# A change to a kernel

A Trainium2 kernel in Tile. Each change is traced through the code before it is run; then its result is given, and at the end why.

## The inputs

From the reference program:

~~~python
kernel_name = 'mk_gnn_preln_d2_gnn_r8_21e7b8'
~~~

The reference program's inputs, by name, type and shape:

~~~text
x: float32 [12500, 256]
src: int32 [200000]
dst: int32 [200000]
edge_weight: float32 [200000]
edge_weight1: float32 [200000, 1]
L0_gnn_weight: float32 [256, 256]
L1_gnn_Wq: float32 [256, 256]
L1_gnn_bq: float32 [256]
L1_gnn_Wk: float32 [256, 256]
L1_gnn_bk: float32 [256]
L1_gnn_Wv: float32 [256, 256]
L1_gnn_bv: float32 [256]
L1_gnn_Wo: float32 [256, 256]
L1_gnn_bo: float32 [256]
~~~

## The kernel

This version passes the check below.

~~~python
from contextlib import ExitStack
import concourse.bass as bass
from concourse import mybir
from concourse.masks import make_identity
F32 = mybir.dt.float32
I32 = mybir.dt.int32
U8 = mybir.dt.uint8
I16 = mybir.dt.int16
ALU = mybir.AluOpType
AF = mybir.ActivationFunctionType
AX = mybir.AxisListType
PSUM = bass.MemoryType.PSUM
DRAM = bass.MemoryType.DRAM
N, E, D, H, DH = 12500, 200000, 256, 8, 32
P = 128
G = 512
W = G // P
NG = (E + G - 1) // G
NBLK = (NG + P - 1) // P
TAIL = E - (NG - 1) * G
NCH = 3
NB = 8
LAG = NB + 3
PRE = 3
ZC = 20
C2 = 4
PRE0, MSB = 2, 6
SB = 4
SMT = ((-1, 0), (1, 1), (1, 2), (2, 2), (3, 0), (3, 0), (3, 2), (3, 2), (3, 2), (4, 0))
def chain(g, w):
    if g < C2:
        return 1 + w % 2
    return (g * W + w) % NCH
def OHT_ACT(g):
    return g % 2 == 0
NBT = (NG + NB - 1) // NB
NP, NJ, CB, CJ = 125, 100, 2, 4
NEG = -3.0e38
EPS = 1e-5
SW = 125
SCALE = float(DH) ** -0.5
def blk(g):
    return g // P, g % P
class Gnn:
    def __init__(self, tc, ins, out):
        self.tc, self.nc, self.i, self.out = tc, tc.nc, ins, out
    def consts(self, cp):
        nc = self.nc
        self.ident = cp.tile([P, P], F32, name="ident")
        make_identity(nc, self.ident)
        it = cp.tile([P, P], I32, name="it")
        nc.gpsimd.iota(it, pattern=[[1, P]], base=0, channel_multiplier=0)
        self.iof = cp.tile([P, P], F32, name="iof")
        nc.vector.tensor_copy(self.iof, it)
        ic = cp.tile([P, 1], I32, name="ic")
        nc.gpsimd.iota(ic, pattern=[[1, 1]], base=0, channel_multiplier=1)
        self.pcol = cp.tile([P, 1], F32, name="pcol")
        nc.vector.tensor_copy(self.pcol, ic)
        self.npcol = cp.tile([P, 1], F32, name="npcol")
        nc.vector.tensor_scalar(self.npcol, self.pcol, -1.0, None, op0=ALU.mult)
        self.trash = cp.tile([P, 1], F32, name="trash")
        nc.vector.tensor_scalar(self.trash, self.pcol, float(N), None, op0=ALU.add)
        self.lower = cp.tile([P, P], F32, name="lower")
        nc.vector.tensor_scalar(self.lower, self.iof, self.pcol, None, op0=ALU.is_lt)
        nb = NB * H
        self.selg = cp.tile([nb, NB], F32, name="selg")
        self.selh = cp.tile([nb, H], F32, name="selh")
        nc.vector.tensor_reduce(self.selg, self.ident[:nb, :nb].rearrange("p (g h) -> p g h", h=H), op=ALU.add, axis=AX.X)
        nc.vector.tensor_reduce(self.selh, self.ident[:nb, :nb].rearrange("p (g h) -> p h g", h=H), op=ALU.add, axis=AX.X)
        self.eps = cp.tile([P, 1], F32, name="eps")
        nc.vector.memset(self.eps, EPS)
    def load_group_rows(self, t, v, b, pad):
        nc = self.nc
        if b < NBLK - 1:
            nc.sync.dma_start(t, v[b * P * G:(b + 1) * P * G].rearrange("(p e) -> p e", e=G))
            return
        r = NG - 1 - b * P
        s = b * P * G
        nc.vector.memset(t, 0.0 if t.dtype == F32 else 0)
        nc.sync.dma_start(t[:r], v[s:s + r * G].rearrange("(p e) -> p e", e=G))
        nc.sync.dma_start(t[r:r + 1, :TAIL], v[s + r * G:E][None, :])
        if pad:
            nc.sync.dma_start(t[r:r + 1, TAIL:, None],
                              bass.AP(tensor=v.tensor, offset=v.offset + E - 1, ap=[[1, 1], [0, G - TAIL], [1, 1]]))
    def cols(self, rows, ng, outs):
        nc = self.nc
        pc = self.tp.tile([P, W, P], F32, name="tps")
        for w in range(W):
            nc.tensor.transpose(pc[:, w, :ng], rows[:ng, w * P:(w + 1) * P], self.ident[:ng, :ng])
        for o in outs:
            nc.scalar.copy(o[:, :ng, :].rearrange("p g w -> p w g"), pc[:, :, :ng])
    def prep_a(self, b):
        nc, cp, wp = self.nc, self.kp, self.wp
        ng = min(P, NG - b * P)
        di = wp.tile([P, G], I32, name="di", bufs=1)
        self.load_group_rows(di, self.i["dst"], b, True)
        ei = wp.tile([P, G], F32, name="ei", bufs=1)
        self.load_group_rows(ei, self.i["edge_weight"], b, False)
        si = wp.tile([P, G], I32, name="si", bufs=1)
        self.load_group_rows(si, self.i["src"], b, True)
        sh = wp.tile([P, G], I16, name="sh", bufs=1)
        nc.vector.tensor_copy(sh, si)
        nc.sync.dma_start(self.SR[b * P:b * P + ng], sh[:ng])
        df = self.k0.tile([P, G], F32, name=f"df{b}")
        nc.vector.tensor_copy(df, di)
        self.df[b] = df
        gb = cp.tile([P, 4], F32, name=f"gb{b}")
        nc.vector.tensor_scalar(gb[:, 0:1], df[:, 0:1], float(N - P), None, op0=ALU.min)
        nc.vector.tensor_copy(gb[:, 1:2], df[:, 0:1])
        nc.vector.tensor_copy(gb[:, 2:3], df[:, G - 1:G])
        nc.vector.tensor_scalar(gb[:, 3:4], df[:, 0:1], 1.0, None, op0=ALU.add)
        gi = cp.tile([P, 4], I32, name=f"gi{b}")
        nc.vector.tensor_copy(gi, gb)
        self.gb[b], self.gi[b] = gb, gi
        l0 = self.k0.tile([P, G], F32, name=f"l0{b}")
        nc.vector.tensor_scalar(l0, df, gb[:, 0:1], None, op0=ALU.subtract)
        self.l0r[b] = l0
        sf = wp.tile([P, G], F32, name="sf", bufs=1)
        nc.vector.tensor_copy(sf, si)
        c = [self.k0.tile([P, P, W], F32, name=f"c{k}{b}") for k in range(3)]
        ci = cp.tile([P, P, W], I32, name=f"ci{b}")
        self.cols(sf, ng, [c[0], ci])
        self.cols(l0, ng, [c[1]])
        self.cols(ei, ng, [c[2]])
        self.csf[b], self.cl0[b], self.cew[b], self.csi[b] = c[0], c[1], c[2], ci
    def layernorm_relu(self, xt, h, r=P):
        nc, wp = self.nc, self.wp
        st = wp.tile([P, 6], F32, name="st")
        nc.vector.bn_stats(st[:r], xt[:r])
        mv = wp.tile([P, 2], F32, name="mv")
        nc.vector.bn_aggr(mv[:r], st[:r])
        sd = wp.tile([P, 2], F32, name="sd")
        nc.scalar.activation(sd[:r, 0:1], mv[:r, 1:2], AF.Sqrt, bias=self.eps[:r])
        nc.vector.reciprocal(sd[:r, 0:1], sd[:r, 0:1])
        nc.vector.scalar_tensor_tensor(sd[:r, 1:2], mv[:r, 0:1], -1.0, sd[:r, 0:1], op0=ALU.mult, op1=ALU.mult)
        nc.scalar.activation(h[:r], xt[:r], AF.Relu, bias=sd[:r, 1:2], scale=sd[:r, 0:1])
    def load_l0(self, g):
        nc, wp = self.nc, self.wp
        b, p = blk(g)
        v = nc.sync.value_load(self.gi[b][p:p + 1, 0:1], min_val=0, max_val=N - P)
        xt = wp.tile([P, D], F32, name="xt", bufs=PRE0 + 2)
        nc.sync.dma_start(xt, self.i["x"][bass.ds(v, P), :])
        sr = wp.tile([P, W, P], I16, name="sr", bufs=PRE0 + 2)
        nc.sync.dma_start(sr.rearrange("p w e -> p (w e)"),
                          bass.AP(tensor=self.SR.tensor, offset=self.SR.offset + g * G, ap=[[0, P], [1, G]]))
        self.ld[g] = xt, sr
    def group_l0(self, g):
        nc, wp = self.nc, self.wp
        b, p = blk(g)
        xt, sr = self.ld.pop(g)
        h = wp.tile([P, D], F32, name="h")
        self.layernorm_relu(xt, h)
        pt = self.tp.tile([P, 2, P], F32, name="pt", bufs=1)
        for k in range(2):
            nc.tensor.transpose(pt[:, k], h[:, k * P:(k + 1) * P], self.ident)
        ht = wp.tile([P, 2, P], F32, name="ht")
        nc.scalar.copy(ht, pt)
        ph = self.tp.tile([P, D], F32, name="ph", bufs=1)
        for k in range(2):
            nc.tensor.matmul(ph, ht[:, k], self.w0[:, k], start=(k == 0), stop=(k == 1))
        hw = wp.tile([P, D], F32, name="hw")
        nc.scalar.copy(hw, ph)
        S = wp.tile([P, W, P], F32, name="S")
        nc.vector.tensor_tensor(S, sr, self.csf[b][:, p, :, None].to_broadcast([P, W, P]), op=ALU.is_equal)
        oh = wp.tile([P, W, P], F32, name="oh")
        cnt = wp.tile([P, W], F32, name="cnt")
        scr = wp.tile([P, P], F32, name="scr")
        for w in range(W):
            nc.vector.tensor_scalar(oh[:, w], self.iof, self.cl0[b][:, p, w:w + 1], self.cew[b][:, p, w:w + 1],
                                    op0=ALU.is_equal, op1=ALU.mult)
            nc.vector.scalar_tensor_tensor(scr, S[:, w], 1.0, self.lower, op0=ALU.mult, op1=ALU.mult,
                                           accum_out=cnt[:, w:w + 1])
        tr = wp.tile([P, W], F32, name="tr")
        nc.vector.tensor_scalar(tr, cnt, 0.0, self.trash, op0=ALU.is_gt, op1=ALU.mult)
        idx = wp.tile([P, W], I32, name="idx", bufs=MSB)
        nc.vector.tensor_tensor(idx, tr, self.csf[b][:, p], op=ALU.max)
        pct = self.tp.tile([P, W, P], F32, name="pct", bufs=2)
        for w in range(W):
            nc.tensor.matmul(pct[:, w], oh[:, w], S[:, w], start=True, stop=True)
        ct = wp.tile([P, W, P], F32, name="ct")
        nc.scalar.copy(ct, pct)
        ms = wp.tile([P, W, D], F32, name="ms", bufs=MSB)
        for a in range(W // 2):
            pm = self.tp.tile([P, 2, D], F32, name="pm", bufs=2)
            for c in range(2):
                nc.tensor.matmul(pm[:, c], ct[:, 2 * a + c], hw, start=True, stop=True)
            nc.scalar.copy(ms[:, 2 * a:2 * a + 2], pm)
        for w in range(W):
            t = self.A[chain(g, w)]
            nc.gpsimd.indirect_dma_start(
                out=t, out_offset=bass.IndirectOffsetOnAxis(ap=idx[:, w:w + 1], axis=0),
                in_=ms[:, w], in_offset=None, compute_op=ALU.add)
    def init_table(self, k, eng):
        nc = self.nc
        t = self.A[k]
        tv = t[:N].rearrange("(p a) d -> p (a d)", p=NP)
        xv = self.i["x"].rearrange("(p a) d -> p (a d)", p=NP)
        n = NJ // ZC * D
        for j in range(ZC):
            s = slice(j * n, (j + 1) * n)
            yield lambda s=s: eng.dma_start(tv[:, s], self.z[:NP, :n] if k else xv[:, s])
        yield lambda: eng.dma_start(t[N:], self.zrow)
    def zero_agg(self, z, eng):
        w = D + H
        q, m = divmod(N + P, P)
        nz = z.shape[1] // w
        av = self.AG[:P * q].rearrange("(p j) d -> p (j d)", p=P)
        for j in range(0, q, nz):
            n = min(nz, q - j)
            yield lambda j=j, n=n: eng.dma_start(av[:, j * w:(j + n) * w], z[:, :n * w])
        yield lambda: eng.dma_start(self.AG[P * q:], z[:m, :w])
    def prep_b(self):
        nc, cp, wp = self.nc, self.kp, self.wp
        self.wt = {}
        for n in ("q", "k", "v", "o"):
            raw = wp.tile([P, 2, D], F32, name="wraw", bufs=1)
            nc.sync.dma_start(raw, self.i["L1_gnn_W" + n].rearrange("(a p) i -> p a i", p=P))
            pw = self.tp.tile([P, 2, D], F32, name="pm", bufs=2)
            for k in range(2):
                for a in range(2):
                    nc.tensor.transpose(pw[:, k, a * P:(a + 1) * P], raw[:, a, k * P:(k + 1) * P], self.ident)
            self.wt[n] = pw
            if n in "kv":
                if n == "k":
                    self.wkv = self.wk.tile([P, 2, 2 * D], F32, name="wkv", bufs=1)
                o = self.wkv[:, :, (n == "v") * D:(n == "v") * D + D]
            else:
                t = (cp if n == "o" else self.wk).tile([P, 2, D], F32, name="wt" + n, bufs=1)
                self.wt[n] = t
                o = t
            nc.scalar.copy(o, pw)
        self.bias = self.wk.tile([P, 4, D], F32, name="bias", bufs=1)
        for k, n in enumerate(("k", "v", "q", "o")):
            v = self.i["L1_gnn_b" + n]
            nc.sync.dma_start(self.bias[:, k], bass.AP(tensor=v.tensor, offset=v.offset, ap=[[0, P], [1, D]]))
    def rows(self, t, c, n):
        return t[:N].rearrange("(p j) d -> p j d", p=NP)[:, c * n:(c + 1) * n]
    def project(self):
        nc, wp, tp = self.nc, self.wp, self.tp
        X, KV, Q, HT = {}, {}, {}, {}
        def head(i):
            c, j = divmod(i, CB)
            if j == 0:
                a = [wp.tile([NP, CB, D], F32, name=f"a{k}") for k in range(NCH)]
                for k in range(NCH):
                    nc.sync.dma_start(a[k], self.rows(self.A[k], c, CB))
                x1 = X[c] = wp.tile([NP, CB, D], F32, name="x1")
                nc.vector.tensor_add(x1, a[1], a[2])
                nc.vector.tensor_add(x1, x1, a[0])
                xb = wp.tile([NP, CB, D], F32, name="xb")
                nc.gpsimd.tensor_add(xb, x1, self.bias[:NP, 3][:, None, :].to_broadcast([NP, CB, D]))
                nc.gpsimd.dma_start(self.rows(self.x1b, c, CB), xb)
                KV[c] = wp.tile([NP, CB, 2 * D], F32, name="kvo")
                Q[c] = wp.tile([NP, CB, D], F32, name="qo")
            h = wp.tile([P, D], F32, name="h", bufs=4)
            self.layernorm_relu(X[c][:, j], h, NP)
            pt = tp.tile([P, 2, P], F32, name="pt", bufs=2)
            for k in range(2):
                nc.tensor.transpose(pt[:, k, :NP], h[:NP, k * P:(k + 1) * P], self.ident[:NP, :NP])
            ht = HT[i] = wp.tile([P, 2, P], F32, name="ht", bufs=3)
            nc.scalar.copy(ht[:, :, :NP], pt[:, :, :NP])
        def tail(i):
            c, j = divmod(i, CB)
            ht = HT.pop(i)
            pkv = tp.tile([P, 2 * D], F32, name="pkv", bufs=2)
            pq = tp.tile([P, D], F32, name="pq", bufs=2)
            for k in range(2):
                nc.tensor.matmul(pkv[:NP], ht[:, k, :NP], self.wkv[:, k], start=(k == 0), stop=(k == 1))
            for k in range(2):
                nc.tensor.matmul(pq[:NP], ht[:, k, :NP], self.wt["q"][:, k], start=(k == 0), stop=(k == 1))
            nc.vector.tensor_add(KV[c][:, j], pkv[:NP], self.bias[:NP, 0:2].rearrange("p a d -> p (a d)"))
            nc.vector.tensor_add(Q[c][:, j], pq[:NP], self.bias[:NP, 2])
            if j == CB - 1:
                nc.scalar.dma_start(self.rows(self.KV, c, CB), KV.pop(c))
                nc.sync.dma_start(self.rows(self.Q, c, CB), Q.pop(c))
        with self.tc.manual_schedule(engines={mybir.EngineType.PE}):
            for i in range(NJ + 1):
                if i < NJ:
                    head(i)
                if i > 0:
                    tail(i - 1)
    def load_prev_rows(self, t, v, b):
        nc = self.nc
        o = b * P * G
        if b == 0:
            nc.sync.dma_start(t[0:1, 0:1], v[0:1][None, :])
            nc.sync.dma_start(t[0:1, 1:], v[0:G - 1][None, :])
            nc.sync.dma_start(t[1:], v[G - 1:P * G - 1].rearrange("(p e) -> p e", e=G))
        elif b < NBLK - 1:
            nc.sync.dma_start(t, v[o - 1:o - 1 + P * G].rearrange("(p e) -> p e", e=G))
        else:
            r = NG - 1 - b * P
            nc.vector.memset(t, 0)
            nc.sync.dma_start(t[:r], v[o - 1:o - 1 + r * G].rearrange("(p e) -> p e", e=G))
            nc.sync.dma_start(t[r:r + 1, :TAIL + 1], v[o - 1 + r * G:E][None, :])
            nc.sync.dma_start(t[r:r + 1, TAIL + 1:, None],
                              bass.AP(tensor=v.tensor, offset=v.offset + E - 1,
                                      ap=[[1, 1], [0, G - TAIL - 1], [1, 1]]))
    def prep_s(self, b):
        nc, wp = self.nc, self.wp
        ng = min(P, NG - b * P)
        df, gb = self.df[b], self.gb[b]
        base, last = gb[:, 1:2], gb[:, 2:3]
        pi = wp.tile([P, G], I32, name="pi", bufs=1)
        self.load_prev_rows(pi, self.i["dst"], b)
        pf = wp.tile([P, G], F32, name="pf", bufs=1)
        nc.vector.tensor_copy(pf, pi)
        ne = wp.tile([P, 1], F32, name="ne")
        nc.vector.tensor_tensor(ne, base, last, op=ALU.not_equal)
        isl = wp.tile([P, G], F32, name="isl", bufs=1)
        nc.vector.tensor_scalar(isl, df, last, ne, op0=ALU.is_equal, op1=ALU.mult)
        sl = wp.tile([P, G], F32, name="sl", bufs=1)
        nc.vector.tensor_scalar(sl, df, base, None, op0=ALU.subtract)
        bad = wp.tile([P, G], F32, name="bad", bufs=1)
        nc.vector.scalar_tensor_tensor(bad, sl, float(P - 2), isl, op0=ALU.is_gt, op1=ALU.is_gt)
        t = wp.tile([P, G], F32, name="t", bufs=1)
        nc.vector.scalar_tensor_tensor(t, sl, float(P - 1), isl, op0=ALU.subtract, op1=ALU.mult)
        nc.vector.tensor_sub(sl, sl, t)
        nc.vector.tensor_scalar(sl, sl, 0.0, 255.0, op0=ALU.max, op1=ALU.min)
        su = wp.tile([P, G], U8, name="su", bufs=1)
        nc.vector.tensor_copy(su, sl)
        nc.sync.dma_start(self.SL[b * P:b * P + ng], su[:ng])
        nc.vector.tensor_scalar(sl, sl, -1.0, None, op0=ALU.mult)
        self.nsl[b] = self.kp.tile([P, P, W], F32, name=f"nsl{b}")
        self.cols(sl, ng, [self.nsl[b]])
        mk = wp.tile([P, G + 4], F32, name="mk", bufs=1)
        nc.vector.tensor_tensor(t, pf, df, op=ALU.not_equal)
        nc.vector.tensor_scalar(mk[:, :G], t, NEG, None, op0=ALU.mult)
        nc.vector.memset(mk[:, 0:1], NEG)
        nc.vector.memset(mk[:, G:], NEG)
        nc.sync.dma_start(self.MK[b * P:b * P + ng], mk[:ng])
        nc.sync.dma_start(self.PD[b * 2 * P:(b + 1) * 2 * P].rearrange("(p c) -> p c", c=2), gb[:, 1:3])
        nc.vector.tensor_tensor(t, pf, df, op=ALU.is_gt)
        nc.vector.tensor_tensor(bad, bad, t, op=ALU.max)
        nc.vector.tensor_reduce(self.fl[:, b, 1:2], bad, op=ALU.max, axis=AX.X)
        nc.vector.tensor_scalar(bad, self.l0r[b], float(P - 1), None, op0=ALU.is_gt)
        nc.vector.tensor_tensor(bad, bad, t, op=ALU.max)
        nc.sync.dma_start(self.LD[b * P * G:b * P * G + ng * G].rearrange("(p e) -> p e", e=G), self.l0r[b][:ng])
        nc.vector.tensor_reduce(self.fl[:, b, 0:1], bad, op=ALU.max, axis=AX.X)
    def load_last(self, b):
        nc = self.nc
        t = self.ql[b] = self.wp.tile([P, D], F32, name=f"ql{b}", bufs=1)
        nc.gpsimd.indirect_dma_start(out=t, out_offset=None, in_=self.Q,
                                     in_offset=bass.IndirectOffsetOnAxis(ap=self.gi[b][:, 2:3], axis=0))
    def load_l1(self, g):
        nc, wp = self.nc, self.wp
        b, p = blk(g)
        i = g % SB
        if i == 0:
            ns = min(SB, NG - g)
            qt = wp.tile([P, SB, D], F32, name="qt")
            sl = wp.tile([P, SB, G], U8, name="slt")
            nc.sync.dma_start(qt[P - 1:P, :ns], self.ql[b][p:p + ns])
            nc.sync.dma_start(sl[:, :ns].rearrange("p g e -> p (g e)"),
                              bass.AP(tensor=self.SL.tensor, offset=self.SL.offset + g * G, ap=[[0, P], [1, ns * G]]))
            self.sb[g // SB] = qt, sl
        qt, sl = self.sb[g // SB]
        v = self.base[g] = nc.sync.value_load(self.gi[b][p:p + 1, 1:2], min_val=0, max_val=N - 1)
        nc.sync.dma_start(qt[:P - 1, i], self.Q[bass.ds(v, P - 1), :])
        kv = wp.tile([P, W, 2 * D], F32, name="kvt", bufs=LAG + PRE + 1)
        for w in range(W):
            nc.gpsimd.indirect_dma_start(out=kv[:, w], out_offset=None, in_=self.KV,
                                         in_offset=bass.IndirectOffsetOnAxis(ap=self.csi[b][:, p, w:w + 1], axis=0))
        self.ld[g] = qt[:, i], sl[:, i], kv
    def onehot_t(self, g):
        nc = self.nc
        oht = self.wp.tile([P, W, P], F32, name="oht")
        sl = self.ld[g][1].rearrange("p (w e) -> p w e", w=W)
        if OHT_ACT(g):
            nc.scalar.activation(oht, sl, AF.Abs, bias=self.npcol)
            nc.scalar.activation(oht, oht, AF.Relu, bias=1.0, scale=-1.0)
        else:
            nc.vector.tensor_scalar(oht, sl, self.pcol, None, op0=ALU.is_equal)
        self.oht[g] = oht
    def onehot(self, g):
        nc = self.nc
        b, p = blk(g)
        oh = self.wp.tile([P, W, P], F32, name="oh")
        for w in range(W):
            nc.scalar.activation(oh[:, w], self.iof, AF.Abs, bias=self.nsl[b][:, p, w:w + 1])
        nc.scalar.activation(oh, oh, AF.Relu, bias=1.0, scale=-1.0)
        self.oh[g] = oh
    def similarity(self, g):
        nc, wp, tp = self.nc, self.wp, self.tp
        i = g % NB
        qt, _, kv = self.ld[g]
        oht = self.oht.pop(g)
        if i == 0:
            self.sim[g // NB] = wp.tile([P, W, NB, H], F32, name="sim")
        sim = self.sim[g // NB]
        pr = wp.tile([P, W, D], F32, name="pr", bufs=1)
        for a in range(2):
            pq = tp.tile([P, 2, D], F32, name="pq", bufs=3)
            for c in range(2):
                nc.tensor.matmul(pq[:, c], oht[:, 2 * a + c], qt, start=True, stop=True)
            nc.vector.tensor_mul(pr[:, 2 * a:2 * a + 2], pq, kv[:, 2 * a:2 * a + 2, :D])
        nc.vector.tensor_reduce(sim[:, :, i, :], pr.rearrange("p w (h d) -> p w h d", h=H), op=ALU.add, axis=AX.X)
    def softmax_steps(self, k):
        nc, wp, tp = self.nc, self.wp, self.tp
        nb = min(NB, NG - k * NB)
        R = nb * H
        T = {}
        def masks():
            mk = T["mk"] = wp.tile([NB * H, G + 4], F32, name="mkt", bufs=1)
            nc.sync.dma_start(mk[:R], bass.AP(tensor=self.MK.tensor, offset=self.MK.offset + k * NB * (G + 4),
                                              ap=[[G + 4, nb], [0, H], [1, G + 4]]))
        def to_rows():
            sim = self.sim.pop(k)
            ps = T["ps"] = tp.tile([NB * H, G], F32, name="ps", bufs=1)
            for w in range(W):
                nc.tensor.transpose(ps[:R, w * P:(w + 1) * P], sim[:, w, :nb].rearrange("p g h -> p (g h)"), self.ident)
        def fwd():
            f = T["f"] = wp.tile([NB * H, G], F32, name="f", bufs=1)
            nc.vector.tensor_tensor_scan(f[:R], T["mk"][:R, :G], T["ps"][:R], NEG, op0=ALU.add, op1=ALU.max)
        def bwd():
            m = T["m"] = wp.tile([NB * H, G], F32, name="m", bufs=1)
            nc.vector.tensor_tensor_scan(m[:R, ::-1], T["mk"][:R, 1:G + 1][:, ::-1], T["f"][:R, ::-1], NEG,
                                         op0=ALU.add, op1=ALU.max)
        def sub():
            nc.vector.tensor_sub(T["f"][:R], T["ps"][:R], T["m"][:R])
            w = T["w"] = wp.tile([NB * H, NB, 2], F32, name="pmw", bufs=2)
            nc.vector.tensor_tensor(w[:R], self.selg[:R, :, None].to_broadcast([R, NB, 2]),
                                    T["m"][:R, None, ::G - 1].to_broadcast([R, NB, 2]), op=ALU.mult)
        def exp():
            e = T["e"] = wp.tile([NB * H, G], F32, name="e", bufs=1)
            nc.scalar.activation(e[:R], T["f"][:R], AF.Exp, scale=SCALE)
        def ends():
            pe = T["pe"] = tp.tile([H, NB * 2], F32, name="pe", bufs=1)
            nc.tensor.matmul(pe, self.selh[:R], T["w"][:R].rearrange("p g c -> p (g c)"), start=True, stop=True)
        def ends_out():
            nc.scalar.copy(self.pm[:, k * NB * 2:(k + 1) * NB * 2], T["pe"])
        def to_cols():
            pp = T["pp"] = tp.tile([P, W, NB, H], F32, name="pp", bufs=1)
            for w in range(W):
                nc.tensor.transpose(pp[:, w, :nb].rearrange("p g h -> p (g h)"), T["e"][:R, w * P:(w + 1) * P],
                                    self.ident[:R, :R])
        def evac():
            pb = self.pb[k] = wp.tile([P, W, NB, H], F32, name="pb")
            nc.scalar.copy(pb[:, :, :nb], T["pp"][:, :, :nb])
        return masks, to_rows, fwd, bwd, sub, exp, to_cols, evac, ends, ends_out
    def weigh(self, g):
        nc, wp = self.nc, self.wp
        kv = self.ld.pop(g)[2]
        pbi = self.pb[g // NB][:, :, g % NB]
        pv = wp.tile([P, W, D + H], F32, name="pv")
        nc.vector.tensor_tensor(pv[:, :, :D].rearrange("p w (h d) -> p w h d", h=H),
                                kv[:, :, D:].rearrange("p w (h d) -> p w h d", h=H),
                                pbi[:, :, :, None].to_broadcast([P, W, H, DH]), op=ALU.mult)
        nc.scalar.copy(pv[:, :, D:], pbi)
        self.pv[g] = pv
    def aggregate(self, g):
        nc, wp, tp = self.nc, self.wp, self.tp
        oh, pv = self.oh.pop(g), self.pv.pop(g)
        pg = tp.tile([P, D + H], F32, name="pg", bufs=2)
        ne = TAIL if g == NG - 1 else G
        nw = (ne + P - 1) // P
        for w in range(nw):
            r = min(P, ne - w * P)
            nc.tensor.matmul(pg, oh[:r, w], pv[:r, w], start=(w == 0), stop=(w == nw - 1))
        self.pg[g] = pg
    def store_agg(self, g):
        nc = self.nc
        i = g % SB
        if i == 0:
            self.ag = self.wp.tile([P, SB, D + H], F32, name="ag")
        ag = self.ag
        nc.scalar.copy(ag[:, i], self.pg.pop(g))
        nc.sync.dma_start(self.AG[bass.ds(self.base.pop(g) + 1, P - 2), :], ag[1:P - 1, i])
        if i == SB - 1 or g == NG - 1:
            nc.sync.dma_start(self.PR[2 * (g - i):2 * g + 2].rearrange("(g c) d -> c g d", c=2), ag[::P - 1, :i + 1])
    def layer1(self):
        self.ld, self.sim, self.pb, self.oht, self.oh, self.pv, self.pg = {}, {}, {}, {}, {}, {}, {}
        self.ql, self.sb, self.base = {}, {}, {}
        todo = {}
        for b in range(1, NBLK):
            todo[b * P - SB - PRE, 0] = [lambda b=b: self.load_last(b)]
        self.load_last(0)
        for k in range(NBT):
            t = min(k * NB + NB - 1, NG - 1)
            for (dt, pos), f in zip(SMT, self.softmax_steps(k)):
                todo.setdefault((t + dt, pos), []).append(f)
        for key, f in self.merge_steps():
            todo.setdefault(key, []).append(f)
        for g in range(PRE):
            self.load_l1(g)
        self.onehot_t(0)
        for t in range(NG + LAG + 2):
            u = t - LAG
            if t + PRE < NG:
                self.load_l1(t + PRE)
            if t + 1 < NG:
                self.onehot_t(t + 1)
            if 0 <= u < NG:
                self.weigh(u)
            if 0 <= u + 1 < NG:
                self.onehot(u + 1)
            for f in todo.get((t, 0), []):
                f()
            if t < NG:
                self.similarity(t)
            for f in todo.get((t, 1), []):
                f()
            if 0 <= u < NG:
                self.aggregate(u)
            for f in todo.get((t, 2), []):
                f()
            if 0 <= u - 1 < NG:
                self.store_agg(u - 1)
    def merge_steps(self):
        nc, wp, tp = self.nc, self.wp, self.tp
        NR = 2 * NG
        KB = (NR + P - 1) // P
        KF = NR // P
        pd = self.PD
        T = {}
        def big():
            return wp.tile([P, W * 2 * D], F32, name="kvt", bufs=LAG + PRE + 1)
        def size(k):
            return min(P, NR - k * P)
        def loads():
            b = big()
            pdr, S = b[:, :KB * P], b[:, KB * P:2 * KB * P].rearrange("p (k e) -> p k e", k=KB)
            pdc = wp.tile([P, KB], F32, name="pdc", bufs=1)
            nc.sync.dma_start(pdr, bass.AP(tensor=pd.tensor, offset=pd.offset, ap=[[0, P], [1, KB * P]]))
            nc.sync.dma_start(pdc[:, :, None], bass.AP(tensor=pd.tensor, offset=pd.offset, ap=[[1, P], [P, KB], [1, 1]]))
            T.update(pdr=pdr, S=S, pdc=pdc)
        def same():
            pdr, S, pdc = T["pdr"], T["S"], T["pdc"]
            cnt = wp.tile([P, KB], F32, name="cntm", bufs=1)
            tr = wp.tile([P, KB], F32, name="trm", bufs=1)
            scr = wp.tile([P, P], F32, name="scrm", bufs=1)
            T["idx"] = wp.tile([P, KB], I32, name="idxm", bufs=1)
            for k in range(KB):
                nc.vector.tensor_scalar(S[:, k], pdr[:, k * P:(k + 1) * P], pdc[:, k:k + 1], None, op0=ALU.is_equal)
                nc.vector.scalar_tensor_tensor(scr, S[:, k], 1.0, self.lower, op0=ALU.mult, op1=ALU.mult,
                                               accum_out=cnt[:, k:k + 1])
            nc.vector.tensor_scalar(tr, cnt, 0.0, self.trash, op0=ALU.is_gt, op1=ALU.mult)
            nc.vector.tensor_tensor(T["idx"], tr, pdc, op=ALU.max)
            b = big()
            mk, f = b[:H, :NR + 1], b[:H, NR + 2:2 * NR + 2]
            nc.vector.memset(mk[:, 0:1], NEG)
            nc.vector.memset(mk[:, NR:], NEG)
            nc.vector.tensor_tensor(mk[:, 1:NR], pdr[:H, 1:NR], pdr[:H, :NR - 1], op=ALU.not_equal)
            nc.vector.tensor_scalar(mk[:, 1:NR], mk[:, 1:NR], NEG, None, op0=ALU.mult)
            T.update(mk=mk, f=f)
        def load_rows():
            T["rt"] = big()[:, :KB * (D + H)].rearrange("p (k d) -> p k d", k=KB)
            for k in range(KF):
                nc.sync.dma_start(T["rt"][:, k], self.PR[k * P:(k + 1) * P])
        def factors():
            mk, f = T["mk"], T["f"]
            pm = self.pm[:, :NR]
            m = T["m"] = big()[:H, :NR]
            nc.vector.tensor_tensor_scan(f, mk[:, :NR], pm, NEG, op0=ALU.add, op1=ALU.max)
            nc.vector.tensor_tensor_scan(m[:, ::-1], mk[:, 1:][:, ::-1], f[:, ::-1], NEG, op0=ALU.add, op1=ALU.max)
            nc.vector.tensor_sub(f, pm, m)
            nc.scalar.activation(m, f, AF.Exp, scale=SCALE)
        def factor_cols():
            pf = T["pf"] = tp.tile([P, KB, H], F32, name="pe", bufs=1)
            fc = T["fc"] = wp.tile([P, KB, H], F32, name="fc", bufs=1)
            for k in range(KB):
                r = size(k)
                nc.tensor.transpose(pf[:r, k], T["m"][:, k * P:k * P + r], self.ident[:H, :H])
            nc.scalar.copy(fc[:, :KF], pf[:, :KF])
            if KF < KB:
                nc.scalar.copy(fc[:size(KF), KF], pf[:size(KF), KF])
        def load_rest():
            if KF < KB:
                nc.sync.dma_start(T["rt"][:size(KF), KF], self.PR[KF * P:NR])
        def block(k):
            r, rt, fc = size(k), T["rt"], T["fc"]
            sc = wp.tile([P, D + H], F32, name="scm", bufs=2)
            nc.vector.tensor_tensor(sc[:r, :D].rearrange("p (h d) -> p h d", h=H),
                                    rt[:r, k, :D].rearrange("p (h d) -> p h d", h=H),
                                    fc[:r, k, :, None].to_broadcast([r, H, DH]), op=ALU.mult)
            nc.vector.tensor_mul(sc[:r, D:], rt[:r, k, D:], fc[:r, k])
            pg = tp.tile([P, D + H], F32, name="pg", bufs=2)
            nc.tensor.matmul(pg[:r], T["S"][:r, k, :r], sc[:r], start=True, stop=True)
            if k == 0:
                T["ms"] = big()[:, :KB * (D + H)].rearrange("p (k d) -> p k d", k=KB)
            ms = T["ms"][:, k]
            nc.scalar.copy(ms[:r], pg[:r])
            nc.gpsimd.indirect_dma_start(
                out=self.AG, out_offset=bass.IndirectOffsetOnAxis(ap=T["idx"][:r, k:k + 1], axis=0),
                in_=ms[:r], in_offset=None, compute_op=ALU.add)
        t = NG + LAG
        return [((NG - 3, 0), loads), ((NG + 1, 0), same), (((KF * P) // 2 + LAG + 1, 2), load_rows),
                ((NG + 4, 0), factors), ((NG + 4, 2), factor_cols), ((t + 1, 0), load_rest)] + [
                    ((t + 1, 0), lambda k=k: block(k)) for k in range(KB)]
    def output(self):
        nc, wp, tp = self.nc, self.wp, self.tp
        X, AN, O, AT = {}, {}, {}, {}
        def head(i):
            c, j = divmod(i, CJ)
            if j == 0:
                a = wp.tile([NP, CJ, D + H], F32, name="ac")
                nc.sync.dma_start(a, self.rows(self.AG, c, CJ))
                X[c] = wp.tile([NP, CJ, D], F32, name="xc")
                nc.scalar.dma_start(X[c], self.rows(self.x1b, c, CJ))
                s = wp.tile([NP, CJ, H], F32, name="s")
                nc.vector.tensor_scalar(s, a[:, :, D:], 1e-30, None, op0=ALU.max)
                nc.vector.reciprocal(s, s)
                AN[c] = wp.tile([NP, CJ, D], F32, name="an")
                nc.vector.tensor_tensor(AN[c].rearrange("p j (h d) -> p j h d", h=H),
                                        a[:, :, :D].rearrange("p j (h d) -> p j h d", h=H),
                                        s[:, :, :, None].to_broadcast([NP, CJ, H, DH]), op=ALU.mult)
                O[c] = wp.tile([NP, CJ, D], F32, name="o")
            pt = tp.tile([P, 2, P], F32, name="ptc", bufs=2)
            for k in range(2):
                nc.tensor.transpose(pt[:, k, :NP], AN[c][:, j, k * P:(k + 1) * P], self.ident[:NP, :NP])
            at = AT[i] = wp.tile([P, 2, P], F32, name="at")
            nc.scalar.copy(at[:, :, :NP], pt[:, :, :NP])
        def tail(i):
            c, j = divmod(i, CJ)
            at = AT.pop(i)
            po = tp.tile([P, D], F32, name="poc", bufs=3)
            for k in range(2):
                nc.tensor.matmul(po[:NP], at[:, k, :NP], self.wt["o"][:, k], start=(k == 0), stop=(k == 1))
            nc.vector.tensor_add(O[c][:, j], po[:NP], X[c][:, j])
            if j == CJ - 1:
                nc.sync.dma_start(self.rows(self.out, c, CJ), O.pop(c))
        with self.tc.manual_schedule(engines={mybir.EngineType.PE}):
            for i in range(NJ + 1):
                if i < NJ:
                    head(i)
                if i > 0:
                    tail(i - 1)
    def flags(self):
        nc, wp = self.nc, self.wp
        r = wp.tile([P, 2], F32, name="flr")
        nc.vector.tensor_reduce(r, self.fl.rearrange("p b c -> p c b"), op=ALU.max, axis=AX.X)
        pt = self.tp.tile([2, P], F32, name="pt", bufs=1)
        nc.tensor.transpose(pt, r, self.ident)
        m = wp.tile([2, 1], F32, name="flm")
        nc.vector.tensor_reduce(m, pt, op=ALU.max, axis=AX.X)
        self.fi = self.kp.tile([2, 1], I32, name="fi")
        nc.vector.tensor_copy(self.fi, m)
    def flag(self, k):
        return self.nc.values_load(self.fi[k:k + 1, 0:1], min_val=0, max_val=1)
    def edge_cols(self, i, names):
        nc, wp = self.nc, self.wp
        out = []
        for n, v, dt in names:
            t = wp.tile([SW, 1], dt, name="e" + n, bufs=1)
            nc.sync.dma_start(t, v[bass.ds(i * SW, SW)][:, None])
            out.append(t)
        return out
    def gather(self, name, tab, idx, width):
        t = self.wp.tile([SW, width], F32, name=name, bufs=1)
        self.nc.gpsimd.indirect_dma_start(out=t, out_offset=None, in_=tab,
                                          in_offset=bass.IndirectOffsetOnAxis(ap=idx[:, 0:1], axis=0))
        return t
    def row_of(self, col):
        pt = self.tp.tile([SW, SW], F32, name="prow", bufs=1)
        self.nc.tensor.transpose(pt, col.to_broadcast([SW, SW]), self.ident[:SW, :SW])
        return pt
    def same(self, idx):
        nc, wp = self.nc, self.wp
        f = wp.tile([SW, 1], F32, name="sff", bufs=1)
        nc.vector.tensor_copy(f, idx)
        S = wp.tile([SW, SW], F32, name="sS", bufs=1)
        nc.vector.tensor_scalar(S, self.row_of(f), f, None, op0=ALU.is_equal)
        scr = wp.tile([SW, SW], F32, name="sscr", bufs=1)
        cnt = wp.tile([SW, 1], F32, name="scnt", bufs=1)
        nc.vector.scalar_tensor_tensor(scr, S, 1.0, self.lower[:SW, :SW], op0=ALU.mult, op1=ALU.mult, accum_out=cnt)
        nc.vector.tensor_scalar(cnt, cnt, 0.0, self.trash[:SW], op0=ALU.is_gt, op1=ALU.mult)
        first = wp.tile([SW, 1], I32, name="sfirst", bufs=1)
        nc.vector.tensor_tensor(first, cnt, f, op=ALU.max)
        return S, first
    def add_rows(self, tab, S, first, val, width):
        nc = self.nc
        ps = self.tp.tile([SW, width], F32, name="padd", bufs=1)
        nc.tensor.matmul(ps, S, val, start=True, stop=True)
        t = self.wp.tile([SW, width], F32, name="sadd", bufs=1)
        nc.scalar.copy(t, ps)
        nc.gpsimd.indirect_dma_start(out=tab, out_offset=bass.IndirectOffsetOnAxis(ap=first[:, 0:1], axis=0),
                                     in_=t, in_offset=None, compute_op=ALU.add)
    def rest_l0(self):
        tc, nc, I = self.tc, self.nc, self.i
        with tc.If(self.flag(0) > 0), tc.tile_pool(name="ws", bufs=1) as self.wp, \
                tc.tile_pool(name="ps", bufs=1, space=PSUM) as self.tp:
            wp = self.wp
            w0 = wp.tile([P, 2, D], F32, name="w0s")
            nc.sync.dma_start(w0, I["L0_gnn_weight"].rearrange("(k p) o -> p k o", p=P))
            with tc.For_i(0, E // SW, 1) as i:
                si, di, ew, l0 = self.edge_cols(i, (("s", I["src"], I32), ("d", I["dst"], I32),
                                                    ("w", I["edge_weight"], F32), ("l", self.LD, F32)))
                xt = self.gather("sx", I["x"], di, D)
                h = wp.tile([SW, D], F32, name="sh")
                self.layernorm_relu(xt, h, SW)
                pt = self.tp.tile([P, 2, SW], F32, name="spt")
                for k in range(2):
                    nc.tensor.transpose(pt[:, k], h[:, k * P:(k + 1) * P], self.ident[:SW, :SW])
                ht = wp.tile([P, 2, SW], F32, name="sht")
                nc.scalar.copy(ht, pt)
                ph = self.tp.tile([SW, D], F32, name="sph")
                for k in range(2):
                    nc.tensor.matmul(ph, ht[:, k], w0[:, k], start=(k == 0), stop=(k == 1))
                a = wp.tile([SW, 2], F32, name="sa")
                nc.vector.tensor_scalar(a[:, 0:1], l0, 0.0, None, op0=ALU.is_lt)
                nc.vector.scalar_tensor_tensor(a[:, 1:2], l0, float(P - 1), a[:, 0:1], op0=ALU.is_gt, op1=ALU.max)
                nc.vector.tensor_mul(a[:, 0:1], a[:, 1:2], ew)
                msg = wp.tile([SW, D], F32, name="smsg")
                nc.vector.tensor_scalar(msg, ph, a[:, 0:1], None, op0=ALU.mult)
                S, first = self.same(si)
                self.add_rows(self.A[0], S, first, msg, D)
    def rest_l1(self):
        tc, nc, I = self.tc, self.nc, self.i
        with tc.If(self.flag(1) > 0), tc.tile_pool(name="ws", bufs=1) as self.wp, \
                tc.tile_pool(name="ps", bufs=1, space=PSUM) as self.tp:
            wp = self.wp
            zz = wp.tile([P, 4 * (D + H)], F32, name="zag")
            nc.vector.memset(zz, 0.0)
            for f in self.zero_agg(zz, nc.sync):
                f()
            z = wp.tile([P, (N + P + P - 1) // P * H], F32, name="zm")
            nc.vector.memset(z, NEG)
            nm = (N + P) // P
            nc.sync.dma_start(self.MT[:nm * P].rearrange("(p j) d -> p (j d)", p=P), z[:, :nm * H])
            nc.sync.dma_start(self.MT[nm * P:], z[:N + P - nm * P, :H])
            with tc.For_i(0, E // SW, 1) as i:
                si, di = self.edge_cols(i, (("s", I["src"], I32), ("d", I["dst"], I32)))
                q = self.gather("sq", self.Q, di, D)
                kv = self.gather("skv", self.KV, si, 2 * D)
                old = self.gather("sm", self.MT, di, H)
                nc.vector.tensor_mul(q, q, kv[:, :D])
                sim = wp.tile([SW, H], F32, name="ssim")
                nc.vector.tensor_reduce(sim, q.rearrange("p (h d) -> p h d", h=H), op=ALU.add, axis=AX.X)
                nc.sync.dma_start(self.SS[bass.ds(i * SW, SW), :], sim)
                S, first = self.same(di)
                nc.vector.tensor_scalar(S, S, 1.0, -NEG, op0=ALU.subtract, op1=ALU.mult)
                new = wp.tile([SW, H], F32, name="snew")
                for hh in range(H):
                    t = wp.tile([SW, SW], F32, name="smx")
                    nc.vector.tensor_tensor(t, self.row_of(sim[:, hh:hh + 1]), S, op=ALU.add)
                    nc.vector.tensor_reduce(new[:, hh:hh + 1], t, op=ALU.max, axis=AX.X)
                nc.vector.tensor_tensor(new, new, old, op=ALU.max)
                nc.gpsimd.indirect_dma_start(out=self.MT, out_offset=bass.IndirectOffsetOnAxis(ap=first[:, 0:1], axis=0),
                                             in_=new, in_offset=None)
            with tc.For_i(0, E // SW, 1) as i:
                si, di = self.edge_cols(i, (("s", I["src"], I32), ("d", I["dst"], I32)))
                kv = self.gather("skv", self.KV, si, 2 * D)
                m = self.gather("sm", self.MT, di, H)
                sim = wp.tile([SW, H], F32, name="ssim")
                nc.sync.dma_start(sim, self.SS[bass.ds(i * SW, SW), :])
                nc.vector.tensor_sub(sim, sim, m)
                pv = wp.tile([SW, D + H], F32, name="spv")
                nc.scalar.activation(pv[:, D:], sim, AF.Exp, scale=SCALE)
                nc.vector.tensor_tensor(pv[:, :D].rearrange("p (h d) -> p h d", h=H),
                                        kv[:, D:].rearrange("p (h d) -> p h d", h=H),
                                        pv[:, D:][:, :, None].to_broadcast([SW, H, DH]), op=ALU.mult)
                S, first = self.same(di)
                self.add_rows(self.AG, S, first, pv, D + H)
    def layer0(self, ng):
        tc, nc = self.tc, self.nc
        with tc.tile_pool(name="k0", bufs=1) as self.k0, tc.tile_pool(name="w0", bufs=2) as self.wp, \
                tc.tile_pool(name="p0", bufs=1, space=PSUM) as self.tp:
            self.z = self.k0.tile([P, NJ // ZC * D], F32, name="z")
            nc.vector.memset(self.z, 0.0)
            self.zrow = self.z[:, :D]
            self.consts(self.kp)
            self.prep_a(0)
            self.w0 = self.k0.tile([P, 2, D], F32, name="w0")
            nc.sync.dma_start(self.w0, self.i["L0_gnn_weight"].rearrange("(k p) o -> p k o", p=P))
            self.ld = {}
            fill = [f for k in (1, 2, 0) for f in self.init_table(k, nc.sync)]
            fill2 = list(self.zero_agg(self.z[:, :D + H], nc.sync))
            todo = {}
            for b in range(1, NBLK):
                todo[24 * b] = lambda b=b: self.prep_a(b)
            for b in range(NBLK):
                todo[100 + 20 * b] = lambda b=b: self.prep_s(b)
            todo[190] = self.flags
            todo[200] = self.prep_b
            todo[210] = lambda: nc.sync.dma_start(self.Q[N:], self.zrow)
            with tc.manual_schedule(engines={mybir.EngineType.SP}):
                for g in range(PRE0):
                    self.load_l0(g)
                    for _ in range(2 * (ZC + 1) // PRE0):
                        fill.pop(0)()
                for g in range(ng):
                    if g + PRE0 < ng:
                        self.load_l0(g + PRE0)
                    self.group_l0(g)
                    if g in todo:
                        todo[g]()
                    for _ in range(6):
                        if fill:
                            fill.pop(0)()
                    if g >= 180 and g % 2 == 0 and fill2:
                        fill2.pop(0)()
    def run(self, hook=lambda k, n: None, ng=NG):
        tc, nc = self.tc, self.nc
        SP = mybir.EngineType.SP
        self.df, self.gb, self.gi, self.l0r = {}, {}, {}, {}
        self.csf, self.cl0, self.cew, self.csi, self.nsl = {}, {}, {}, {}, {}
        with ExitStack() as es:
            cp = es.enter_context(tc.tile_pool(name="c", bufs=1))
            self.dp = es.enter_context(tc.tile_pool(name="dram", bufs=1, space=DRAM))
            self.kp = cp
            self.KV = self.dp.tile([N, 2 * D], F32, name="KV")
            self.Q = self.dp.tile([N + P, D], F32, name="Q")
            self.SR = self.dp.tile([NG, G], I16, name="SR")
            self.SL = self.dp.tile([NG, G], U8, name="SL")
            self.MK = self.dp.tile([NG, G + 4], F32, name="MK")
            self.PD = self.dp.tile([NBLK * 2 * P], F32, name="PD")
            self.PR = self.dp.tile([2 * NG, D + H], F32, name="PR")
            self.LD = self.dp.tile([NG * G], F32, name="LD")
            self.MT = self.dp.tile([N + P, H], F32, name="MT")
            self.SS = self.dp.tile([E, H], F32, name="SS")
            self.AG = self.dp.tile([N + P, D + H], F32, name="AG")
            self.fl = cp.tile([P, NBLK, 2], F32, name="fl")
            self.pm = cp.tile([H, NBT * NB * 2], F32, name="pm")
            self.x1b = self.dp.tile([N, D], F32, name="x1b")
            self.A = [self.dp.tile([N + P, D], F32, name=f"acc{k}") for k in range(NCH)]
            with tc.tile_pool(name="wk", bufs=1) as self.wk:
                self.layer0(ng)
                self.rest_l0()
                hook(self, "l0")
                with tc.tile_pool(name="wB", bufs=2) as self.wp, \
                        tc.tile_pool(name="pB", bufs=1, space=PSUM) as self.tp:
                    self.project()
            hook(self, "b")
            with tc.tile_pool(name="w1", bufs=2) as self.wp, tc.tile_pool(name="p1", bufs=1, space=PSUM) as self.tp:
                with tc.manual_schedule(engines={SP, mybir.EngineType.PE, mybir.EngineType.DVE,
                                                 mybir.EngineType.Activation, mybir.EngineType.Pool}):
                    self.layer1()
            hook(self, "l1")
            self.rest_l1()
            hook(self, "m")
            with tc.tile_pool(name="w3", bufs=3) as self.wp, tc.tile_pool(name="p3", bufs=1, space=PSUM) as self.tp:
                self.output()
def gnn_kernel(tc, x, src, dst, edge_weight, edge_weight1, L0_gnn_weight, L1_gnn_Wq, L1_gnn_bq, L1_gnn_Wk,
               L1_gnn_bk, L1_gnn_Wv, L1_gnn_bv, L1_gnn_Wo, L1_gnn_bo, out):
    ins = {k: v for k, v in locals().items() if k not in ("tc", "out")}
    Gnn(tc, ins, out).run()
_INS = ['x', 'src', 'dst', 'edge_weight', 'edge_weight1', 'L0_gnn_weight', 'L1_gnn_Wq', 'L1_gnn_bq', 'L1_gnn_Wk',
        'L1_gnn_bk', 'L1_gnn_Wv', 'L1_gnn_bv', 'L1_gnn_Wo', 'L1_gnn_bo']
def kernel(**inputs):
    import numpy as np
    import concourse.bacc as bacc
    import concourse.tile as tile
    from concourse.bass_utils import run_bass_kernel_spmd
    nc = bacc.Bacc("TRN2", target_bir_lowering=False, num_devices=1)
    arrays, args = {}, {}
    for name in _INS:
        a = np.ascontiguousarray(inputs[name])
        arrays["in_" + name] = a
        args[name] = nc.dram_tensor("in_" + name, a.shape, mybir.dt.from_np(a.dtype), kind="ExternalInput").ap()
    args["out"] = nc.dram_tensor("out_0", (N, D), F32, kind="ExternalOutput").ap()
    with tile.TileContext(nc) as tc:
        gnn_kernel(tc, **args)
    r = run_bass_kernel_spmd(nc, [arrays], core_ids=[0])
    return r.results[0]["out_0"]
~~~

## The check

Each version is built for the chip and then run in the instruction-level simulator with its race detector on. The run must end, and the outputs must be finite and agree with the reference within bounds. A version can fail by a data race, a semaphore race, a deadlock, NaN or inf, wrong values, a read of memory that it has not written, or a refusal by the build. The simulator fills memory that was never written with NaN and refuses most reads of bytes that still belong to an earlier tile. Tile gives a tile its slot at its first write; tiles of one tag take their slots in the order in which the code first writes them, while other ready work may be reordered; a deadlock over slots is found when the kernel is built.

## Change 1, to the kernel above

~~~diff
--- before.py
+++ after.py
@@ -465,12 +465,14 @@
             self.ag = self.wp.tile([P, SB, D + H], F32, name="ag")
         ag = self.ag
         nc.scalar.copy(ag[:, i], self.pg.pop(g))
-        nc.sync.dma_start(self.AG[bass.ds(self.base.pop(g) + 1, P - 2), :], ag[1:P - 1, i])
+        st = nc.sync.dma_start(self.AG[bass.ds(self.base.pop(g) + 1, P - 2), :], ag[1:P - 1, i])
+        for m in self.merged:
+            self.tc.declare_no_dep(st.ins, m.ins, reason="rows of later groups")
         if i == SB - 1 or g == NG - 1:
             nc.sync.dma_start(self.PR[2 * (g - i):2 * g + 2].rearrange("(g c) d -> c g d", c=2), ag[::P - 1, :i + 1])
     def layer1(self):
         self.ld, self.sim, self.pb, self.oht, self.oh, self.pv, self.pg = {}, {}, {}, {}, {}, {}, {}
-        self.ql, self.sb, self.base = {}, {}, {}
+        self.ql, self.sb, self.base, self.merged = {}, {}, {}, []
         todo = {}
         for b in range(1, NBLK):
             todo[b * P - SB - PRE, 0] = [lambda b=b: self.load_last(b)]
@@ -506,6 +508,8 @@
                 f()
             if 0 <= u - 1 < NG:
                 self.store_agg(u - 1)
+            for f in todo.get((t, 3), []):
+                f()
     def merge_steps(self):
         nc, wp, tp = self.nc, self.wp, self.tp
         NR = 2 * NG
@@ -580,13 +584,14 @@
                 T["ms"] = big()[:, :KB * (D + H)].rearrange("p (k d) -> p k d", k=KB)
             ms = T["ms"][:, k]
             nc.scalar.copy(ms[:r], pg[:r])
-            nc.gpsimd.indirect_dma_start(
+            st = nc.gpsimd.indirect_dma_start(
                 out=self.AG, out_offset=bass.IndirectOffsetOnAxis(ap=T["idx"][:r, k:k + 1], axis=0),
                 in_=ms[:r], in_offset=None, compute_op=ALU.add)
+            self.merged.append(st)
         t = NG + LAG
         return [((NG - 3, 0), loads), ((NG + 1, 0), same), (((KF * P) // 2 + LAG + 1, 2), load_rows),
                 ((NG + 4, 0), factors), ((NG + 4, 2), factor_cols), ((t + 1, 0), load_rest)] + [
-                    ((t + 1, 0), lambda k=k: block(k)) for k in range(KB)]
+                    ((NG + 7 + k // 2 if k < KF else t + 1, 3), lambda k=k: block(k)) for k in range(KB)]
     def output(self):
         nc, wp, tp = self.nc, self.wp, self.tp
         X, AN, O, AT = {}, {}, {}, {}
~~~

### Trace

1. The diff, in order.
 - `store_agg`: the AG store's handle is kept, and `declare_no_dep` is called between it and every handle in `self.merged`. It touches DRAM tile AG.
 - `layer1` init: `self.merged = []`.
 - `layer1` loop: a fourth position, `(t, 3)`, after `store_agg(u - 1)`.
 - `block`: the indirect accumulate into AG is kept as `st` and appended to `self.merged`.
 - `merge_steps` schedule: blocks 0 to 5 move from t+1 to `NG + 7 + k // 2`, position 3; block 6 stays at t+1 but moves to position 3. Tags `scm`, `pg` and `kvt` (for `ms`) are now used earlier.

2. Constants. NG = ceil(200000/512) = 391, TAIL = 320, LAG = 11. NR = 782, KB = 7, KF = 6, size(6) = 14. The loop runs t = 0..403. Blocks 0,1 are at t = 398, blocks 2,3 at 399, blocks 4,5 at 400, and block 6 at 403. `store_agg` at step t handles g = t-12, so 386 at 398, 387 at 399, 388 at 400, 389 at 401 and 390 at 402.

3. Are the inputs of block 0 ready at t = 398? `factors` runs at (395, 0) and `factor_cols` at (395, 2). `same` runs at (392, 0) and sets S and idx. `load_rows` runs at (384+12 = 396, 2). It reads PR rows 0..767, groups 0..383. With SB = 6, 383 % 6 = 5, so PR rows for 378..383 are stored at t = 395, before that load. Block 6 needs PR rows 768..781: the last PR store is at t = 402 and `load_rest` is at (403, 0), before position 3. Every read has its writer earlier in code order.

4. Can `pg`, with 2 buffers, lock up? At t = 398, aggregate(387) holds one slot until store_agg(387) at t = 399. store_agg(386) has copied out the other, so block 0 takes it and frees it with `nc.scalar.copy(ms[:r], pg[:r])`. Block 1 needs a slot while 387 still holds its own. Slots come from a free pool, so block 1 can reuse block 0's slot, whose release precedes it on ACT. Strict rotation would instead tie it to store_agg(387)'s copy, later on ACT. The free pool closes this. At t = 399, aggregate(388) takes the free slot, store_agg(387) frees one, and blocks 2 and 3 share that one. The same holds at 400.

5. `kvt`: the merge takes five `big()` tiles in all. Group tiles stop at load_l1(390), t = 387, and `weigh` releases one per step, leaving room for `ms` at 398 among 15 buffers. `scm` has 2 buffers and each is consumed by the matmul that follows. PSUM banks are unchanged, as no tag is added.

6. Now the removed orders. Which AG rows does a merge block write? idx is `max(tr, pdc)`, with tr = trash = N + p where an earlier entry of the same block has the same node. Entries are (first node, last node) per group. First occurrences in blocks 0..5 go to nodes of groups 0..383, at most last(383). With sorted dst, stores 387..390 begin at base(g)+1, above last(383). So for real rows the reason "rows of later groups" holds.

7. What of the trash rows 12500..12627? A node has 16 edges on average, so a boundary usually falls inside a node and last(g) equals base(g+1). Entry p = 2, 4, ... then repeats entry p-1, `cnt` > 0, and idx = 12500 + p. Each block writes by accumulation to many even trash rows: 12502, 12504 and so on.

8. Do the later stores reach those rows? `self.AG[bass.ds(self.base.pop(g) + 1, P - 2), :]` always writes 126 rows. About 32 nodes fit a group, if destinations are spread evenly, so base(387) is near 387·32 = 12384 and the store covers about 12385..12510. base(388) near 12416 reaches 12542, base(389) near 12448 reaches 12574, base(390) near 12480 reaches 12606. Even at the low end, base(390) holds the last 320 edges' first node, close to N, so its 126-row window crosses N. So, if destinations are spread evenly, stores 387..390 write trash rows 12502, 12504, ... that blocks 0..5 also write.

9. Does anything else order the pair? Take block 1's accumulate (t = 398, gpsimd queue) and store 388 (t = 400, sync queue). Store 388 waits for the ACT copy into `ag`, which waits for a `pg` matmul. ACT order puts that after `copy(ms)`, the accumulate's producer, not after its completion. Nothing on PE, DVE, ACT or SP at steps 398..402 consumes the result of the accumulate. `ms` is one tile not rewritten in those slices, and `idx` is not rewritten. The only edge was Tile's write-after-write dependency on AG, which `declare_no_dep` names for removal. The Trainium skill's DMA page says nothing orders DMAs across the 16 engines and only the completion semaphore does, and that a plain write landing inside an accumulate's read-modify-write is lost.

10. The other direction: block 2 at t = 399 comes after store 387, and no declaration names that pair afterwards, so its dependency stays. Store 388 against store 387 overlaps in real rows. Whether the tracker keeps that edge once merge writers lie between is not visible in the printed lines; the finding does not need it.

11. Would values change? `output` reads `t[:N]` only, and trash rows are never read there. Stores beyond the real slots carry finite zeros from the one-hot matmul. So the collision leaves the output right, but it is still two unordered writes to the same DRAM bytes. Block 6 at t = 403 comes after all stores and keeps its dependencies.

12. Weighing. Readiness, slots and real rows close. What remains is the overlap in rows 12500 and up between blocks 0..5 and stores 387..390, with the sole ordering edge removed. It is present on any sorted, roughly uniform input. The race detector should be met first, as a data race in AG. The residual chance of passing lies in how the detector treats indirect accumulates or declared exemptions, which the lines do not show.

Verdict before the run: it fails with a data race (chance of passing: 20 in 100).

### Result

The version failed with a data race.

~~~text
RaceCondition: Single-core race (core 0)
WRITE(AG_70) without proper synchronization with prior op WRITE(AG_70) that updates DMASW0_49 to 6384, but this WRITE only waited on DMASW0_49 >= 6368. Both are SDMA packets (numbered per (queue, engine) ring, over the whole run, in the order their producers registered them): prior is packet #3182 on SWDGE queue 0 (qPoolDynamic) engine 0; current is packets on HWDGE queue of SP (qSPDynamicHW) engines 0,1,2,3,4,5,6,7,8,9,10,11,12,13 (#2329 on engine 0): different DMA queues, and nothing but a waited semaphore orders packets across queues. Remedy: wait the earlier DMA's semaphore before issuing  [cut]
Prior Instruction I-56480 :  PL DMACopy wait:S[Activation_49]>=6328 out=[dt.float32@AG_70_set:[[264, 12628], [1, 264]]] in=[dt.float32@kvt_56476_set:[[2048, 128], [1, 264]], dt.int32@idxm_56303_set:[[7, 128], [1, 1]], R[Pool_last_index_56478]] queue=qPoolDynamic mode=Copy oob_is_err=True cce_op=AluOpType.add single_packet=False ant_dge_precooked=False  update:S[DMASW0_49]+=16
Current Instruction I-56568 :  SP DMACopy wait:S[Activation_49]>=6349 out=[dt.float32@AG_70_set:R[SP_tmp_77670][[264, 126], [1, 264]], R64[SP_bcreg1_lo:SP_bcreg1_hi]] in=[dt.float32@ag_56539_set+1320:[[1056, 126], [1, 264]], R64[SP_bcreg1_lo:SP_bcreg1_hi]] queue=qSPDynamicHW mode=Copy oob_is_err=True cce_op=AluOpType.bypass single_packet=False ant_dge_precooked=True  update:S[DMAHW3_49]+=16
~~~

## Trying a fix

Steps 7 to 9 found it. Prior I-56480 is block 0's accumulate (`idxm`, `kvt`, no offset); current I-56568 is store 389 (`ag` +1320, slot 1 of 4), short of DMASW0_49 6384. The message is cut. Merge trash needs zeroed rows that no 126-row store reaches.

~~~diff
--- before.py
+++ after.py
@@ -203,5 +203,5 @@
     def zero_agg(self, z, eng):
         w = D + H
-        q, m = divmod(N + P, P)
+        q, m = divmod(N + 2 * P, P)
         nz = z.shape[1] // w
         av = self.AG[:P * q].rearrange("(p j) d -> p (j d)", p=P)
@@ -540,4 +540,6 @@
                                                accum_out=cnt[:, k:k + 1])
             nc.vector.tensor_scalar(tr, cnt, 0.0, self.trash, op0=ALU.is_gt, op1=ALU.mult)
+            nc.vector.tensor_scalar(cnt, cnt, 0.0, float(P), op0=ALU.is_gt, op1=ALU.mult)
+            nc.vector.tensor_add(tr, tr, cnt)
             nc.vector.tensor_tensor(T["idx"], tr, pdc, op=ALU.max)
             b = big()
@@ -814,5 +816,5 @@
             self.MT = self.dp.tile([N + P, H], F32, name="MT")
             self.SS = self.dp.tile([E, H], F32, name="SS")
-            self.AG = self.dp.tile([N + P, D + H], F32, name="AG")
+            self.AG = self.dp.tile([N + 2 * P, D + H], F32, name="AG")
             self.fl = cp.tile([P, NBLK, 2], F32, name="fl")
             self.pm = cp.tile([H, NBT * NB * 2], F32, name="pm")
~~~

Stores end at row 12625 at most; merge trash starts at 12628 and ends by 12755, inside 12756 zeroed rows. Zeroing takes 100 pieces, and 106 even steps from 180 to 390 offer room. No tile is added. The risks are a detector that counts an indirect write as the whole of AG, as the printed pattern might suggest, and a store-to-store edge lost behind the merge writers. Chance of passing: 55 in 100.

The patched version passed the check.

The run confirms that the exempted pairs of accumulate and store may stay unordered once repeated nodes go to rows 12628 and up. The patch cures the shared trash rows and keeps the early blocks and the exemption. It gives up only 128 more AG rows, one more zeroing piece and two Vector operations. The pass contradicts the forecast's worry that an indirect write counts as the whole of AG. It was not run on a chip.

## Why change 1 failed

The rule that decides it: two DMA writes of the same DRAM bytes on different queues need, as the message puts it, a waited semaphore between them, and a dependency that is all that orders them may be declared away only if the rows that the two may write are disjoint, spill rows included. It comes from the message, and the Trainium skill's DMA page also leaves two DMA writes unordered unless the first one's completion semaphore is waited for.

Before the change every block ran at t + 1 = 403, after store 390, with Tile's dependency on AG in place.

On a chip the race is real, but the shared rows are trash that `t[:N]` never reads, so this pair should leave the output right (not run).

The trace in hindsight. Steps 6 to 9 decided it: the reason holds for real rows and fails on trash rows, and no other wait orders the pair.

Step 3 is false in "With SB = 6, 383 % 6 = 5, so PR rows for 378..383": `SB = 4`, 383 % 4 = 3, and the rows are those of groups 380..383. They are still stored at t = 395, so readiness holds.

Step 12 is false in "blocks 0..5 and stores 387..390, with the sole ordering edge removed": store 387 is exempted only from blocks 0 and 1, store 388 from 0 to 3.

Step 8's bases rest on a guess of even spread. The results settle that the checker objects to shared rows despite the exemption, and that it accepts the exempted pairs in the patched version, where the rows are disjoint. Why store 389 is named before 387 stays open.

To carry over. When a dependency between two writers of one tile is declared away as disjoint and no other wait orders them, check every row that each may write: here the spill rows that duplicate indices are sent to, and the full width of the last windows, as well as the real rows.
